# A change to a kernel

A Trainium2 kernel in raw Bass. Each change is traced through the code before it is run; then its result is given, and at the end why.

## The inputs

From the reference program:

~~~python
kernel_name = 'mk_adaln_ffn_d1_seqx_r2_7ba202'
~~~

The reference program's inputs, by name, type and shape:

~~~text
x: float32 [8, 512, 512]
cond_8: float32 [8, 8]
L0_cond_W_base: float32 [512, 512]
L0_cond_b_base: float32 [512]
L0_cond_As: float32 [8, 16, 512]
L0_cond_Bs: float32 [8, 512, 16]
L0_ffn_w1: float32 [8, 512, 256]
L0_ffn_b1: float32 [8, 256]
L0_ffn_w2: float32 [8, 256, 512]
L0_ffn_b2: float32 [8, 512]
L0_ffn_centroids: float32 [8, 512]
L0_ffn_w_route: float32 [8, 512]
~~~

## The kernel

This version passes the check below. Parts that the changes do not touch are left out, as marked.

~~~python
from contextlib import ExitStack
import concourse.bass as bass
from concourse import mybir
P = 128
F32 = mybir.dt.float32
F32R = mybir.dt.float32r
BF16 = mybir.dt.bfloat16
FP16 = mybir.dt.float16
I32 = mybir.dt.int32
ALU = mybir.AluOpType
ACT = mybir.ActivationFunctionType
AX_X = mybir.AxisListType.X
IDENT, TRI, IOTA, TOKEN = 0, P, 2 * P, 3 * P
SCALING = 2.0
NORM_EPS = 1e-12
def wait(eng, sem, value):
    if isinstance(value, int) and value <= 0:
        return
    eng.wait_ge(sem, value)
def wait_before(eng, met, sem, value):
    if not isinstance(value, int):
        value = eng.to_reg(value)
    eng.wait_ge(*met)
    eng.wait_ge(sem, value)
def adaln_moe(nc, xT, x, consts, cond, base_wT, base_w, base_b, base_bT, lora_a, lora_b, lora_bT, weights, b1, b2, centroids, w_route, out):
    T, D = x.shape
    B = cond.shape[1]
    E = w_route.shape[0]
    F = b1.shape[1] // E * P
    KC, FC = D // P, F // P
    NT = T // P
    TB = NT // B
    SLOTS = 2 * P
    ROW = D + E
    WCOLS = weights.shape[1]
    W2_AT = WCOLS // 2
    WCH = WCOLS // NT
    LIST = NT
    E2 = 2 * E
    assert TB == 4 and KC == 4 and FC == 2 and WCH == D
    xc_rows = nc.dram_tensor("xc_rows", (T, ROW), F32, kind="Internal").ap()
    xc_tiles = xc_rows.rearrange("(n p) d -> p n d", p=P)
    with ExitStack() as ctx:
        def sb(stack, name, shape, dt):
            return stack.enter_context(nc.sbuf_tensor(name, shape, dt))
        def ps(stack, name, shape, dt=F32):
            return stack.enter_context(nc.psum_tensor(name, shape, dt))
        def sem(name):
            return ctx.enter_context(nc.semaphore(name))
        setup = ExitStack()
        sb(setup, "setup_at", [P, WCOLS - 4352], F32)
        base_nat = sb(setup, "base_nat", [P, KC, D], F32)
        b_nat = sb(setup, "b_nat", [P, KC, P], F32)
        bias_nat = sb(setup, "bias_nat", [P, KC, P], F32)
        router = sb(setup, "router", [E2, D], F32)
# ... lines 56 to 59 left out
        routerT = sb(setup, "routerT", [P, KC, E2], F32)
# ... lines 61 to 66 left out
        ident = sb(ctx, "ident", [P, P], F32)
# ... lines 68 to 91 left out
        bias = sb(one, "bias", [P, D], F32)
        squares = sb(one, "squares", [P, D], BF16)
        cond_sb = sb(one, "cond_sb", [P, B], F32)
        router_base = sb(one, "router_base", [P, KC, E2], F32)
        router_b = sb(one, "router_b", [P, E2], F32)
        router_wb = sb(one, "router_wb", [P, E2], F32)
        router_bias = sb(one, "router_bias", [P, E2], F32)
# ... lines 99 to 125 left out
        ps_scores = ps(one, "ps_scores", [P, TB, 2, E2])
        ps_rank = ps(one, "ps_rank", [P, TB + 1, E])
        ps_router = ps(one, "ps_router", [P, KC, E2])
        ps_list = ps(one, "ps_list", [P, E, LIST])
        one.close()
        two = ExitStack()
# ... lines 132 to 139 left out
        b2_sb = sb(two, "b2_sb", [P, E, D], F32)
        gate_table = sb(two, "gate_table", [P, E * LIST + 4, E], F32)
        gate_now = sb(two, "gate_now", [P, 2], F32)
        gather_ix = [sb(two, f"gather_ix{a}", [P, 1], I32) for a in range(2)]
        scatter_ix = [sb(two, f"scatter_ix{a}", [P, 1], I32) for a in range(2)]
        ps_rows = ps(two, "ps_rows", [P, 2, KC, P])
        ps_hid = ps(two, "ps_hid", [P, FC, D])
        ps_y = ps(two, "ps_y", [P, 2, D])
        two.close()
        lora_in = sem("lora_in")
        small_in = sem("small_in")
        base_in = sem("base_in")
        b1_in = sem("b1_in")
        router_in = sem("router_in")
        nat_in = sem("nat_in")
        x_loaded = [sem(f"x_loaded{i}") for i in range(2)]
        w_loaded = [sem(f"w_loaded{i}") for i in range(2)]
        out_init = sem("out_init")
        setup_step = sem("setup_step")
        a_split = sem("a_split")
        c_sum = sem("c_sum")
        c_root = sem("c_root")
        router_made = sem("router_made")
        router_kept = sem("router_kept")
        router_weighed = sem("router_weighed")
        router_merged = sem("router_merged")
        router_step = sem("router_step")
        x_hi_done = sem("x_hi_done")
# ... lines 168 to 176 left out
        linear_done = sem("linear_done")
# ... lines 178 to 181 left out
        scored = sem("scored")
# ... lines 183 to 204 left out
        scattered = [sem(f"scattered{a}") for a in range(2)]
# ... lines 206 to 216 left out
        LORA = 3 * 16
        SMALL = 3 * 16
        ROUTER = 3 * 16
        NAT = 3 * 16
        ROUTE, GATE, SLOT, SCORES = 6, 4, 6, 2
        block = ctx.enter_context(nc.Block())
        def over_batches(eng, batch):
            batch(0, 0, False)
            batch(1, 1, False)
            with eng.Fori(2, B - 1) as b:
                batch(b, 2, False)
            batch(B - 1, 2, True)
        def weigh(eng, b):
            wait(eng, lora_done, b * KC)
            wait(eng, wb_lo_done, b)
            eng.tensor_tensor(wb[:], b_sb[:], cond_sb[:, bass.ds(b, 1)].to_broadcast([P, D]), ALU.mult)\
                .then_inc(wb_done, 1)
        def wb_low(eng, b):
            wait(eng, wb_hi_done, b + 1)
            eng.tensor_tensor(wb_lo[:], wb[:], wb_hi[:].bitcast(F32), ALU.subtract).then_inc(wb_lo_done, 1)
        def over_tiles(eng, stage, started):
            eng.wait_ge(starts_step, started)
            first = 0
            for e in range(E):
                last = eng.value_load(starts[0:1, e + 1:e + 2], min_val=0, max_val=LIST // 2 * (e + 1) - 2) + 2
                stage(first, e, e - 1)
                with eng.Fori(first + 1, last) as g:
                    stage(g, e, e)
                first = last
            return first
        @block.sync
        def _(sp):
            def load(dst, src, semaphore):
                sp.dma_start(dst, src).then_inc(semaphore, 16)
            def x_tile(n):
                return xT[bass.ds(n * P, P), :].rearrange("p (k t) -> p k t", k=KC)
            def load_weights(b, half):
                wait(sp, w_hi_done, (b - 1) * TB + 2 * half + 2)
                at = bass.ds((b * TB + 2 * half) * WCH, 2 * WCH)
                sp.dma_start(w_raw[:, at], weights[:, at]).then_inc(w_loaded[half], 16)
            chunks = "p (k o) -> p k o"
            load(a_raw[:], lora_a, lora_in)
            load(b_sb[:], lora_b, lora_in)
            load(cond_sb[:], cond, lora_in)
            load(x_in[0][:], x_tile(0), x_loaded[0])
            load(router[0:E, :], centroids, router_in)
            load(base_sb[:], base_wT.rearrange(chunks, k=KC), base_in)
            load(router[E:E2, :], w_route, router_in)
            load(ident[:], consts[:, IDENT:IDENT + P], router_in)
            load(b_nat[:], lora_bT.rearrange(chunks, k=KC), nat_in)
            load(bias_col[:], base_bT, nat_in)
            load(base_nat[:], base_w.rearrange(chunks, k=KC), nat_in)
            load(bias[:], base_b.partition_broadcast(P), base_in)
            load(x_in[1][:], x_tile(1), x_loaded[1])
            load_weights(0, 0)
            load(iota_f[:], consts[:, IOTA:IOTA + P], small_in)
            load(tri_f[:], consts[:, TRI:TRI + P], small_in)
            load(token_f[:], consts[:, TOKEN:TOKEN + NT], small_in)
            load(b1_sb[:], b1, b1_in)
            sp.sem_inc(gates_stored, 16)
            sp.wait_ge(x_lo_done, 1)
            load(x_in[0][:], x_tile(2), x_loaded[0])
            def batch(b, before, last):
                for t in range(TB):
                    n = b * TB + t
                    if not (last and t >= TB - 3):
                        wait(sp, x_lo_done, n + 2)
                        load(x_in[(t + 3) % 2][:], x_tile(n + 3), x_loaded[(t + 3) % 2])
                    if not (last and t >= TB - 2):
                        sp.dma_start(out[bass.ds(n * P, P), :], x[bass.ds(n * P, P), :]).then_inc(out_init, 16)
                    if t == 0:
                        load_weights(b, 1)
                    if t == 2 and not last:
                        load_weights(b + 1, 0)
                    wait(sp, xc_done, n + 1)
                    sp.dma_start(xc_rows[bass.ds(n * P, P), 0:D], xc[t % 2][:]).then_inc(xc_stored[t % 2], 16)
                    if t == 3 and before:
                        store_gates(b - 1)
            def store_gates(b):
                wait(sp, gate_step, (b + 1) * GATE)
                sp.dma_start(xc_tiles[:, bass.ds(b * TB, TB), D:ROW], gates[:]).then_inc(gates_stored, 16)
            over_batches(sp, batch)
            store_gates(B - 1)
            sp.wait_ge(list_summed, B + 1)
            for i in range(2):
                sp.wait_ge(xc_stored[i], 16 * (NT // 2))
            load(b2_sb[:], b2.rearrange("e d -> (e d)").partition_broadcast(P).rearrange("p (e d) -> p e d", e=E), b2_in)
        @block.gpsimd
        def _(pool):
            def x_low(n, t):
                wait(pool, x_hi_done, n + 1)
                pool.tensor_tensor(x_lo[t % 2][:], x_in[t % 2][:], x_hi[t % 2][:].bitcast(F32), ALU.subtract)\
                    .then_inc(x_lo_done, 1)
            x_low(0, 0)
            for a in range(2):
                at = slice((NT - 2 + a) * P, (NT - 1 + a) * P)
                pool.dma_start(out[at, :], x[at, :]).then_inc(scattered[a], 16)
            def batch(b, before, last):
                for t in range(TB):
                    n = b * TB + t
                    if t == 0 and not last:
                        weigh(pool, b + 1)
                    if not (last and t == TB - 1):
                        x_low(n + 1, t + 1)
                    if t == 0 and not last:
                        wb_low(pool, b + 1)
                    wait(pool, w_hi_done, n + 1)
                    at = bass.ds(n * WCH, WCH)
                    pool.tensor_tensor(w_lo[:, at], w_raw[:, at], w_hi[:, at].bitcast(F32), ALU.subtract)\
                        .then_inc(w_lo_done, 1)
            over_batches(pool, batch)
            pool.wait_ge(tiles_step, 3)
            pool.memset(starts[:, 0:1], -2).then_inc(starts_step, 1)
            for e in range(E):
                pool.wait_ge(starts_step, e + 1)
                pool.tensor_tensor(starts[:, e + 1:e + 2], starts[:, e:e + 1], tiles_i[:, e:e + 1], ALU.add)\
                    .then_inc(starts_step, 1)
            met = (list_ready, E)
            def gather(g, a):
                wait(pool, rows_turned, 2 * g + a - 1)
                wait(pool, gate_kept, 2 * g + a - 1)
                pool.tensor_copy(gather_ix[a][:], lists[:, bass.ds(2 * g + a, 1)]).then_inc(gather_ix_done, 1)
                wait_before(pool, met, gather_ix_done, 2 * g + a + 1)
                pool.indirect_dma_start(rows[a][:], None, xc_rows,
                                        bass.IndirectOffsetOnAxis(ap=gather_ix[a][:, 0:1], axis=0))\
                    .then_inc(gathered[a], 16)
            def scatter(g, a):
                pool.tensor_copy(scatter_ix[a][:], lists[:, bass.ds(2 * g + a, 1)]).then_inc(scatter_ix_done, 1)
                pool.wait_ge(y_scaled, 2 * g + a + 3)
                wait_before(pool, met, scatter_ix_done, 2 * g + a + 1)
                pool.indirect_dma_start(out, bass.IndirectOffsetOnAxis(ap=scatter_ix[a][:, 0:1], axis=0),
                                        y_out[a][:], None, compute_op=ALU.add).then_inc(scattered[a], 16)
            def scattered_before(g):
                for a in range(2):
                    pool.wait_ge(scattered[a], 16 * (g + 1))
            for i in range(2):
                pool.wait_ge(xc_stored[i], 16 * (NT // 2))
            pool.wait_ge(gates_stored, 16 * (B + 1))
            pool.wait_ge(out_init, 16 * (NT - 2))
            pool.wait_ge(list_ready, E)
            for g in range(2):
                for a in range(2):
                    gather(g, a)
            def stage(g, e, e_before):
                for a in range(2):
                    gather(g + 2, a)
                if not isinstance(g, int):
                    scattered_before(g - 1)
                    for a in range(2):
                        scatter(g - 1, a)
            g = over_tiles(pool, stage, E + 1)
            scattered_before(g - 1)
            for a in range(2):
                scatter(g - 1, a)
            scattered_before(g)
            for a in range(2):
                pool.wait_ge(gathered[a], 16 * (g + 2))
        @block.scalar
        def _(act):
            act.wait_ge(lora_in, LORA)
            act.activation(a_hi[:], a_raw[:], ACT.Copy).then_inc(a_split, 1)
            def x_high(n, t):
                wait(act, x_loaded[t % 2], (n // 2 + 1) * 16 if isinstance(n, int) else (n - t) * 8 + (t // 2 + 1) * 16)
                wait(act, linear_done, n - 1)
                act.activation(x_hi[t % 2][:], x_in[t % 2][:], ACT.Copy).then_inc(x_hi_done, 1)
            def wb_high(b):
                wait(act, wb_done, b + 1)
                act.activation(wb_hi[:], wb[:], ACT.Copy).then_inc(wb_hi_done, 1)
            def merged_high(b, k):
                wait(act, merged_done, b * KC + k + 1)
                if k < KC - 1:
                    wait(act, merged_used, (b - 1) * (KC - 1) + k + 1)
                else:
                    wait(act, linear_done, b * TB)
                act.activation(merged_hi[:, k, :], merged[:, k % 3, :], ACT.Copy).then_inc(merged_hi_done, 1)
            def square(n, t, b):
                wait(act, xc_done, n + 1)
                wait(act, squares_done, n)
                if t == 0:
                    wait(act, norms_done, b)
                act.activation(squares[:], xc[t % 2][:], ACT.Square, accum_out=sumsq[:, t:t + 1])\
                    .then_inc(squares_done, 1)
            def root(b):
                wait(act, squares_done, TB * (b + 1))
                act.activation(norms[:], sumsq[:], ACT.Sqrt).then_inc(norms_done, 1)
            def power(b):
                wait(act, route_step, b * ROUTE + 6)
                act.activation(powers[:], shifted[:], ACT.Exp).then_inc(powers_done, 1)
            wb_high(0)
            x_high(0, 0)
            act.wait_ge(router_in, ROUTER)
            act.activation(squares[0:E, :], router[0:E, :], ACT.Square, accum_out=c_norm[:, 0:1]).then_inc(c_sum, 1)
            act.wait_ge(c_sum, 1)
            act.activation(c_norm[:, 1:2], c_norm[:, 0:1], ACT.Sqrt).then_inc(c_root, 1)
            for k in range(KC):
                merged_high(0, k)
            def batch(b, before, last):
                for t in range(TB):
                    n = b * TB + t
                    if t == 0 and not last:
                        wb_high(b + 1)
                    if not (last and t == TB - 1):
                        x_high(n + 1, t + 1)
                    if t == TB - 1 and not last:
                        merged_high(b + 1, 0)
                        merged_high(b + 1, 1)
                    if before or t >= 1:
                        square(n - 1, (t - 1) % TB, b)
                    if t == 0 and before:
                        root(b - 1)
                    if t == TB - 1 and not last:
                        merged_high(b + 1, 2)
                    wait(act, w_loaded[t // 2], b * 16 + 16)
                    at = bass.ds(n * WCH, WCH)
                    act.activation(w_hi[:, at], w_raw[:, at], ACT.Copy).then_inc(w_hi_done, 1)
                    if t == 1 and before:
                        power(b - 1)
                    if t == TB - 1 and not last:
                        merged_high(b + 1, 3)
            over_batches(act, batch)
# ... lines 437 to 439 left out
            def gelu(g, f, e):
                wait(act, up_done, 2 * g + f + 1)
                wait(act, h_lo_done, 2 * g)
                act.activation(hid[:, f, :], ps_hid[:, f, 0:SLOTS], ACT.Gelu, bias=b1_sb[:, e * FC + f:e * FC + f + 1])\
                    .then_inc(gelu_done, 1)
            def gathered_high(g, a):
                wait(act, rows_turned, 2 * g + a + 1)
                wait(act, up_done, 2 * g)
                act.activation(g_hi[:, :, a * P:(a + 1) * P], ps_rows[:, a, :, :], ACT.Copy).then_inc(g_hi_done, 1)
            def hidden_high(g, a):
                wait(act, gelu_done, 2 * g + 2)
                wait(act, down_done, 2 * g - 1 + a if not isinstance(g, int) else (2 * g - 1 + a if g else 0))
                act.activation(h_hi[:, :, a * P:(a + 1) * P], hid[:, :, a * P:(a + 1) * P], ACT.Copy)\
                    .then_inc(h_hi_done, 1)
            def scale(g, a):
                act.wait_ge(y_biased, 2 * g + a + 3)
                act.wait_ge(scattered[a], 16 * (g + 1))
                act.activation(y_out[a][:], y_raw[a][:], ACT.Identity, scale=gate_now[:, a:a + 1])\
                    .then_inc(y_scaled, 1)
# ... lines 459 to 462 left out
            def stage(g, e, e_before):
                for f in range(FC):
                    gelu(g, f, e)
                for a in range(2):
                    gathered_high(g + 1, a)
                for a in range(2):
                    hidden_high(g, a)
                if not isinstance(g, int):
                    for a in range(2):
                        scale(g - 1, a)
# ... lines 473 to 476 left out
        def _(vec):
            def stepper(semaphore, start):
                count = [0]
                def step(instruction):
                    instruction.then_inc(semaphore, 1)
                    count[0] += 1
                    vec.wait_ge(semaphore, start + count[0])
                return step
# ... lines 485 to 490 left out
            step(vec.memset(lists[:], 0))
            def merge(b, k):
                wait(vec, lora_done, b * KC + k + 1)
                wait(vec, merged_lo_done, (b - 1) * KC + k + 1 if k < KC - 1 else b * KC + 1)
                vec.tensor_tensor(merged[:, k % 3, :], ps_wb[k % 2][:], base_sb[:, k, :], ALU.add).then_inc(merged_done, 1)
            def merged_low(b, k):
                wait(vec, merged_hi_done, b * KC + k + 1)
                vec.tensor_tensor(merged_lo[:, k, :], merged[:, k % 3, :], merged_hi[:, k, :].bitcast(F32), ALU.subtract)\
                    .then_inc(merged_lo_done, 1)
            def linear_out(n, t):
                wait(vec, linear_done, n + 1)
                wait(vec, squares_done, n - 1)
                wait(vec, xc_stored[t % 2], n // 2 * 16 if isinstance(n, int) else (n - t) * 8 + t // 2 * 16)
                vec.tensor_tensor(xc[t % 2][:], ps_xc[t % 2][:], bias[:], ALU.add).then_inc(xc_done, 1)
            def keep_scores(b):
                step = stepper(scores_step, b * SCORES)
                wait(vec, scored, TB * (b + 1))
                step(vec.tensor_tensor(scores[:], ps_scores[:, :, 0, :],
                                       router_bias[:].unsqueeze(1).to_broadcast([P, TB, E2]), ALU.add))
                step(vec.tensor_tensor(scores[:], scores[:], ps_scores[:, :, 1, :], ALU.add))
            def weigh_router(b):
                wait(vec, router_merged, b)
                vec.tensor_scalar(router_wb[:], router_b[:], cond_sb[:, bass.ds(b, 1)], None, ALU.mult)\
                    .then_inc(router_weighed, 1)
            def split_router(b):
                step = stepper(router_step, b * 3)
                wait(vec, router_merged, b + 1)
                wait(vec, scored, b * TB)
                step(vec.tensor_tensor(router_x[:], ps_router[:], router_base[:], ALU.add))
                step(vec.tensor_copy(router_split[:, :, 0, :], router_x[:]))
                step(vec.tensor_tensor(router_split[:, :, 1, :], router_x[:],
                                       router_split[:, :, 0, :].bitcast(F32), ALU.subtract))
            def norm(b):
                step = stepper(route_step, b * ROUTE)
                wait(vec, norms_done, b + 1)
                step(vec.tensor_scalar(inv_norm[:], norms[:], NORM_EPS, None, ALU.max))
                step(vec.reciprocal(inv_norm[:], inv_norm[:]))
            def choose(b):
                step = stepper(route_step, b * ROUTE + 2)
                step(vec.tensor_tensor(logits[:], scores[:, :, 0:E],
                                       inv_norm[:].unsqueeze(2).to_broadcast([P, TB, E]), ALU.mult))
                vec.tensor_tensor(logits[:], logits[:], scores[:, :, E:E2], ALU.add).then_inc(route_step, 1)
                wait_before(vec, (small_in, SMALL), route_step, b * ROUTE + 4)
                for t in range(TB):
                    last = vec.max(top[:, t, :], logits[:, t, :])
                step = stepper(route_step, b * ROUTE + 4)
                step(last)
                wait(vec, ranked, b)
                vec.tensor_tensor(mask[:, 0:TB, :], logits[:], top[:, :, 1:2].to_broadcast([P, TB, E]), ALU.is_ge)\
                    .then_inc(mask_done, 1)
                step(vec.tensor_tensor(shifted[:], logits[:], top[:, :, 0:1].to_broadcast([P, TB, E]), ALU.subtract))
                vec.wait_ge(mask_done, b + 1)
            def gate(b):
                step = stepper(gate_step, b * GATE)
                wait(vec, powers_done, b + 1)
                step(vec.tensor_tensor(powers[:], powers[:], mask[:, 0:TB, :], ALU.mult))
                step(vec.tensor_reduce(total[:], powers[:], AX_X, ALU.add))
                step(vec.reciprocal(total[:], total[:]))
                wait(vec, gates_stored, 16 * (b + 1))
                step(vec.tensor_tensor(gates[:], powers[:], total[:].unsqueeze(2).to_broadcast([P, TB, E]), ALU.mult))
            def base_slots(b):
                step = stepper(slot_step, b * SLOT)
                at = bass.ds(b * TB, TB)
                step(vec.tensor_tensor(rev_chosen[:], rev[:, at].unsqueeze(2).to_broadcast([P, TB, E]),
                                       mask[:, 0:TB, :], ALU.mult))
                step(vec.tensor_tensor(slot_base[:], rev[:, at].unsqueeze(2).to_broadcast([P, TB, E]),
                                       rev_chosen[:], ALU.subtract))
                step(vec.tensor_tensor(slot_base[:], slot_base[:],
                                       chosen_sum[:].unsqueeze(1).to_broadcast([P, TB, E]), ALU.add))
            def slots(b):
                step = stepper(slot_step, b * SLOT + 3)
                wait(vec, ranked, b + 1)
                wait(vec, row_hot_done, b * TB)
                step(vec.tensor_tensor(slot[:], ps_rank[:, 0:TB, :], slot_base[:], ALU.add))
                step(vec.tensor_scalar(slot_row[:], slot[:], P - 1, None, ALU.bitwise_and))
                step(vec.tensor_scalar(slot_col[:], slot[:], P.bit_length() - 1, None, ALU.logical_shift_right))
                vec.tensor_tensor(chosen_sum[:], chosen_sum[:], ps_rank[:, TB, :], ALU.add).then_inc(chosen_summed, 1)
                vec.wait_ge(chosen_summed, b + 1)
            def row_one_hot(b, t):
                wait(vec, slot_step, b * SLOT + 6)
                wait(vec, listed, b)
                vec.tensor_tensor(row_hot[:, t, :, :], iota_h[:].unsqueeze(1).to_broadcast([P, E, P]),
                                  slot_row[:, t, :].unsqueeze(2).to_broadcast([P, E, P]), ALU.is_equal)\
                    .then_inc(row_hot_done, 1)
            def col_one_hot(b):
                wait(vec, listed, b)
                vec.tensor_tensor(col_hot[:].rearrange("p t e c -> p (t e) c"),
                                  iota_h[:, 0:LIST].unsqueeze(1).to_broadcast([P, TB * E, LIST]),
                                  slot_col[:].rearrange("p t e -> p (t e)").unsqueeze(2).to_broadcast([P, TB * E, LIST]),
                                  ALU.is_equal).then_inc(col_hot_done, 1)
            def col_times_token(b, t):
                wait(vec, col_hot_done, b * (TB + 1) + 1)
                vec.tensor_scalar(col_hot[:, t, :, :], col_hot[:, t, :, :], token_f[:, bass.ds(b * TB + t, 1)], None,
                                  ALU.mult).then_inc(col_hot_done, 1)
            def sum_lists(b):
                wait(vec, listed, b + 1)
                wait(vec, list_summed, b + 1)
                vec.tensor_tensor(list_sums[:], list_sums[:], ps_list[:], ALU.add).then_inc(list_summed, 1)
            vec.sem_inc(list_summed, 1)
            vec.wait_ge(lora_in, LORA)
            step(vec.tensor_scalar(cond_sb[:], cond_sb[:], SCALING, None, ALU.mult))
            weigh(vec, 0)
            wb_low(vec, 0)
            vec.wait_ge(a_split, 1)
            vec.tensor_tensor(a_lo[:], a_raw[:], a_hi[:].bitcast(F32), ALU.subtract).then_inc(setup_step, 1)
            vec.wait_ge(base_in, 32)
            merge(0, 0)
            merge(0, 1)
            vec.wait_ge(c_root, 1)
            step = stepper(setup_step, 7)
            step(vec.tensor_scalar(c_norm[:, 2:3], c_norm[:, 1:2], NORM_EPS, None, ALU.max))
            step(vec.reciprocal(c_norm[:, 3:4], c_norm[:, 2:3]))
            step(vec.tensor_scalar(router[0:E, :], router[0:E, :], c_norm[:, 3:4], None, ALU.mult))
            vec.wait_ge(nat_in, NAT)
            step(vec.tensor_copy(bias_nat[:], bias_col[:].unsqueeze(2).to_broadcast([P, KC, P])))
            merged_low(0, 0)
            merge(0, 2)
            vec.wait_ge(router_made, 1)
            vec.tensor_copy(routerT[:], ps_scores[:, :, 0, :]).then_inc(router_kept, 1)
            merged_low(0, 1)
            merge(0, 3)
            vec.wait_ge(router_made, 2)
            vec.tensor_copy(router_b[:], ps_rank[:, 0:2, :].rearrange("p a e -> p (a e)")).then_inc(router_kept, 1)
            vec.wait_ge(router_kept, 2)
            weigh_router(0)
            merged_low(0, 2)
            vec.wait_ge(router_made, 3)
            vec.tensor_copy(router_bias[:], ps_list[:, 0, 0:E2]).then_inc(router_kept, 1)
            merged_low(0, 3)
            vec.wait_ge(router_made, 4)
            vec.tensor_copy(router_base[:], ps_router[:]).then_inc(router_kept, 1)
            vec.wait_ge(router_kept, 4)
            split_router(0)
            vec.wait_ge(small_in, SMALL)
            step(vec.tensor_copy(tri[:], tri_f[:]))
            step(vec.tensor_copy(iota_h[:], iota_f[:]))
            step(vec.tensor_scalar(rev[:], token_f[:], -1.0, float(T // 2 - 1), ALU.mult, ALU.add))
            def batch(b, before, last):
                for t in range(TB):
                    n = b * TB + t
                    if t == 0 and not last:
                        weigh_router(b + 1)
                    if t == 1 and before == 2:
                        sum_lists(b - 2)
                    if t == 1 and not last:
                        merge(b + 1, 0)
                    if t == 1 and before:
                        norm(b - 1)
                        choose(b - 1)
                        base_slots(b - 1)
                    if t == 2 and not last:
                        merge(b + 1, 1)
                    if t == TB - 1 and not last:
                        merged_low(b + 1, 0)
                        merged_low(b + 1, 1)
                    linear_out(n, t)
                    if t == 1 and before:
                        slots(b - 1)
                    if t == 2 and before:
                        col_one_hot(b - 1)
                        gate(b - 1)
                        for i in range(TB):
                            col_times_token(b - 1, i)
                    if t == 2 and not last:
                        merge(b + 1, 2)
                    if t == 2 and before:
                        row_one_hot(b - 1, 0)
                    if t == TB - 1 and not last:
                        merge(b + 1, TB - 1)
                        merged_low(b + 1, 2)
                        merged_low(b + 1, 3)
                    if t == TB - 1:
                        keep_scores(b)
                        if not last:
                            split_router(b + 1)
                        if before:
                            for i in range(1, TB):
                                row_one_hot(b - 1, i)
            over_batches(vec, batch)
            norm(B - 1)
            choose(B - 1)
            base_slots(B - 1)
            slots(B - 1)
            sum_lists(B - 2)
            col_one_hot(B - 1)
            for t in range(TB):
                col_times_token(B - 1, t)
            for t in range(TB):
                row_one_hot(B - 1, t)
            gate(B - 1)
            step = stepper(tiles_step, 0)
            step(vec.tensor_scalar(tiles_i[:], chosen_sum[:], float(SLOTS - 1), None, ALU.add))
            step(vec.tensor_scalar(tiles_i[:], tiles_i[:], SLOTS.bit_length() - 1, None, ALU.logical_shift_right))
            step(vec.tensor_scalar(tiles_i[:], tiles_i[:], 2.0, None, ALU.max))
            sum_lists(B - 1)
            vec.wait_ge(list_summed, B + 1)
            vec.wait_ge(starts_step, E + 1)
# ... lines 688 to 693 left out
            def gathered_low(g, a):
                wait(vec, g_hi_done, 2 * g + a + 1)
                vec.tensor_tensor(g_lo[:, :, a * P:(a + 1) * P], ps_rows[:, a, :, :],
                                  g_hi[:, :, a * P:(a + 1) * P].bitcast(F32), ALU.subtract).then_inc(g_lo_done, 1)
                vec.wait_ge(gathered[a], 16 * (g + 1))
                vec.tensor_copy(gate_table[:, bass.ds(2 * g + a, 1), :], rows[a][:, D:ROW].unsqueeze(1))\
                    .then_inc(gate_kept, 1)
            def hidden_low(g, a):
                wait(vec, h_hi_done, 2 * g + a + 1)
                half = slice(a * P, (a + 1) * P)
                vec.tensor_tensor(h_lo[:, :, half], hid[:, :, half], h_hi[:, :, half].bitcast(F32), ALU.subtract)\
                    .then_inc(h_lo_done, 1)
            def add_bias(g, a, e):
                vec.wait_ge(y_scaled, 2 * g + a + 1)
                vec.tensor_copy(gate_now[:, a:a + 1], gate_table[:, bass.ds(2 * g + a, 1), e])
                vec.wait_ge(down_done, 2 * g + a + 1)
                vec.tensor_tensor(y_raw[a][:], ps_y[:, a, :], b2_sb[:, e, :], ALU.add).then_inc(y_biased, 1)
# ... lines 711 to 713 left out
            def stage(g, e, e_before):
                for a in range(2):
                    gathered_low(g + 1, a)
                for a in range(2):
                    hidden_low(g, a)
                if not isinstance(g, int):
                    for a in range(2):
                        add_bias(g - 1, a, e_before)
# ... lines 722 to 725 left out
        def _(pe):
            def split_product(dst, sta, mov, start, stop):
                pe.matmul(dst, sta[0], mov[0], start=start, stop=False)
                pe.matmul(dst, sta[0], mov[1], start=False, stop=False)
                return pe.matmul(dst, sta[1], mov[0], start=False, stop=stop)
            def adapters(b, k):
                if k == 0:
                    wait(pe, wb_lo_done, b + 1)
                wait(pe, merged_done, b * KC + k - 1)
                cols = slice(k * P, (k + 1) * P)
                split_product(ps_wb[k % 2][:], (a_hi[:, cols], a_lo[:, cols]), (wb_hi[:], wb_lo[:]), True, True)\
                    .then_inc(lora_done, 1)
            def linear(n, b, t):
                wait(pe, x_lo_done, n + 1)
                wait(pe, xc_done, n - 1)
                for k in range(KC):
                    if t == 0:
                        wait(pe, merged_lo_done, b * KC + k + 1)
                    last = split_product(ps_xc[t % 2][:], (x_hi[t % 2][:, k, :], x_lo[t % 2][:, k, :]),
                                         (merged_hi[:, k, :], merged_lo[:, k, :]), k == 0, k == KC - 1)
                    if t == TB - 1 and k < KC - 1:
                        last.then_inc(merged_used, 1)
                last.then_inc(linear_done, 1)
            def score(n, b, t):
                wait(pe, x_lo_done, n + 1)
                if t == 0:
                    wait(pe, router_step, (b + 1) * 3)
                    wait(pe, scores_step, b * SCORES)
                for k in range(KC):
                    pe.matmul(ps_scores[:, t, :, :], x_hi[t % 2][:, k, :], router_split[:, k, :, :],
                              start=(k == 0), stop=False)
                    last = pe.matmul(ps_scores[:, t, 0, :], x_lo[t % 2][:, k, :], router_split[:, k, 0, :],
                                     start=False, stop=(k == KC - 1))
                last.then_inc(scored, 1)
            def merge_router(b):
                wait(pe, router_weighed, b + 1)
                wait(pe, router_step, b * 3)
                for k in range(KC):
                    last = pe.matmul(ps_router[:, k, :], a_raw[:, k * P:(k + 1) * P], router_wb[:], start=True, stop=True)
                last.then_inc(router_merged, 1)
            def rank_tokens(b):
                wait(pe, mask_done, b + 1)
                wait(pe, chosen_summed, b)
                pe.matmul(ps_rank[:], tri[:], mask[:], start=True, stop=False)
                for i in range(1, TB + 1):
                    last = pe.matmul(ps_rank[:, i:TB + 1, :], ones[:], mask[:, 0:TB + 1 - i, :],
                                     start=False, stop=(i == TB))
                last.then_inc(ranked, 1)
            def make_lists(b):
                wait(pe, row_hot_done, (b + 1) * TB)
                wait(pe, col_hot_done, (b + 1) * (TB + 1))
                wait(pe, list_summed, b + 1)
                for e in range(E):
                    for t in range(TB):
                        last = pe.matmul(ps_list[:, e, :], row_hot[:, t, e, :], col_hot[:, t, e, :],
                                         start=(t == 0), stop=(t == TB - 1))
                last.then_inc(listed, 1)
            pe.wait_ge(setup_step, 7)
            adapters(0, 0)
            adapters(0, 1)
            pe.wait_ge(setup_step, 10)
            for k in range(KC):
                last = pe.transpose(ps_scores[:, k, 0, :], router[:, k * P:(k + 1) * P], ident[0:E2, 0:E2])
            last.then_inc(router_made, 1)
            adapters(0, 2)
            pe.wait_ge(router_kept, 1)
            pe.wait_ge(nat_in, NAT)
            for k in range(KC):
                last = pe.matmul(ps_rank[:, 0:2, :].rearrange("p a e -> p (a e)"), b_nat[:, k, :], routerT[:, k, :],
                                 start=(k == 0), stop=(k == KC - 1))
            last.then_inc(router_made, 1)
            adapters(0, 3)
            pe.wait_ge(setup_step, 11)
            for k in range(KC):
                last = pe.matmul(ps_list[:, 0, 0:E2], bias_nat[:, k, :], routerT[:, k, :],
                                 start=(k == 0), stop=(k == KC - 1))
            last.then_inc(router_made, 1)
            for c in range(KC):
                for k in range(KC):
                    last = pe.matmul(ps_router[:, c, :], base_nat[:, k, c * P:(c + 1) * P], routerT[:, k, :],
                                     start=(k == 0), stop=(k == KC - 1))
            last.then_inc(router_made, 1)
            pe.wait_ge(router_kept, 4)
            merge_router(0)
            def batch(b, before, last):
                for t in range(TB):
                    n = b * TB + t
                    score(n, b, t)
                    linear(n, b, t)
                    if t < 3 and not last:
                        adapters(b + 1, t)
                    if t == 2 and not last:
                        adapters(b + 1, 3)
                    if t == 0 and before == 2:
                        make_lists(b - 2)
                    if t == 1 and not last:
                        merge_router(b + 1)
                    if t == 1 and before:
                        rank_tokens(b - 1)
            over_batches(pe, batch)
            make_lists(B - 2)
            rank_tokens(B - 1)
            make_lists(B - 1)
            pe.wait_ge(list_summed, B + 1)
            def turn_rows(g, a):
                pe.wait_ge(gathered[a], 16 * (g + 1))
                wait(pe, g_lo_done, 2 * g + a - 1)
                for k in range(KC):
                    last = pe.transpose(ps_rows[:, a, k, :], rows[a][:, k * P:(k + 1) * P], ident[:])
                last.then_inc(rows_turned, 1)
            def up(g, e):
                wait(pe, g_lo_done, 2 * g + 2)
                for f in range(FC):
                    wait(pe, gelu_done, 2 * g - 1 + f if not isinstance(g, int) or g else 0)
                    for k in range(KC):
                        at = e * KC * F + k * F + f * P
                        last = split_product(ps_hid[:, f, 0:SLOTS], (w_hi[:, at:at + P], w_lo[:, at:at + P]),
                                             (g_hi[:, k, :], g_lo[:, k, :]), k == 0, k == KC - 1)
                    last.then_inc(up_done, 1)
            def down(g, a, e):
                pe.wait_ge(h_lo_done, 2 * g + a + 1)
                pe.wait_ge(y_biased, 2 * g + a + 1)
                half = slice(a * P, (a + 1) * P)
                for f in range(FC):
                    at = W2_AT + e * FC * D + f * D
                    last = split_product(ps_y[:, a, :], (h_hi[:, f, half], h_lo[:, f, half]),
                                         (w_hi[:, at:at + D], w_lo[:, at:at + D]), f == 0, f == FC - 1)
                last.then_inc(down_done, 1)
            for a in range(2):
                turn_rows(0, a)
            def stage(g, e, e_before):
                up(g, e)
                for a in range(2):
                    turn_rows(g + 1, a)
                if not isinstance(g, int):
                    for a in range(2):
                        down(g - 1, a, e_before)
# ... lines 863 to 865 left out
def kernel(**inputs):
# ... lines 867 to 870 left out
    Bn, S, D = x.shape
    T = Bn * S
# ... lines 873 to 877 left out
    E, _, F = w1.shape
    rank = a_mat.shape[1]
    KC, FC, NT = D // P, F // P, T // P
# ... lines 881 to 907 left out
    for name, a in arrays.items():
        a = np.ascontiguousarray(a)
        feeds[f"in_{name}"] = a
        args.append(nc.dram_tensor(f"in_{name}", a.shape, mybir.dt.from_np(a.dtype), kind="ExternalInput").ap())
    out = nc.dram_tensor("out_0", (T, D), F32, kind="ExternalOutput").ap()
# ... lines 913 to 916 left out
~~~

## The check

Each version is built for the chip and then run in the instruction-level simulator with its race detector on. The run must end, and the outputs must be finite and agree with the reference within bounds. A version can fail by a data race, a semaphore race, a deadlock, NaN or inf, wrong values, a read of memory that it has not written, or a refusal by the build. The simulator fills memory that was never written with NaN and refuses most reads of bytes that still belong to an earlier tile.

## Change 1, to the kernel above

~~~diff
--- before.py
+++ after.py
@@ -149,6 +149,7 @@
         lora_in = sem("lora_in")
         small_in = sem("small_in")
         base_in = sem("base_in")
+        bias_in = sem("bias_in")
         b1_in = sem("b1_in")
         router_in = sem("router_in")
         nat_in = sem("nat_in")
@@ -261,12 +262,12 @@
             load(x_in[0][:], x_tile(0), x_loaded[0])
             load(router[0:E, :], centroids, router_in)
             load(base_sb[:], base_wT.rearrange(chunks, k=KC), base_in)
+            load(bias[:], base_b.partition_broadcast(P), bias_in)
             load(router[E:E2, :], w_route, router_in)
             load(ident[:], consts[:, IDENT:IDENT + P], router_in)
             load(b_nat[:], lora_bT.rearrange(chunks, k=KC), nat_in)
             load(bias_col[:], base_bT, nat_in)
             load(base_nat[:], base_w.rearrange(chunks, k=KC), nat_in)
-            load(bias[:], base_b.partition_broadcast(P), base_in)
             load(x_in[1][:], x_tile(1), x_loaded[1])
             load_weights(0, 0)
             load(iota_f[:], consts[:, IOTA:IOTA + P], small_in)
@@ -308,9 +309,6 @@
                 pool.tensor_tensor(x_lo[t % 2][:], x_in[t % 2][:], x_hi[t % 2][:].bitcast(F32), ALU.subtract)\
                     .then_inc(x_lo_done, 1)
             x_low(0, 0)
-            for a in range(2):
-                at = slice((NT - 2 + a) * P, (NT - 1 + a) * P)
-                pool.dma_start(out[at, :], x[at, :]).then_inc(scattered[a], 16)
             def batch(b, before, last):
                 for t in range(TB):
                     n = b * TB + t
@@ -324,6 +322,9 @@
                     at = bass.ds(n * WCH, WCH)
                     pool.tensor_tensor(w_lo[:, at], w_raw[:, at], w_hi[:, at].bitcast(F32), ALU.subtract)\
                         .then_inc(w_lo_done, 1)
+                    if t < 2 and last:
+                        at = slice((NT - 2 + t) * P, (NT - 1 + t) * P)
+                        pool.dma_start(out[at, :], x[at, :]).then_inc(scattered[t], 16)
             over_batches(pool, batch)
             pool.wait_ge(tiles_step, 3)
             pool.memset(starts[:, 0:1], -2).then_inc(starts_step, 1)
@@ -378,6 +379,7 @@
             def x_high(n, t):
                 wait(act, x_loaded[t % 2], (n // 2 + 1) * 16 if isinstance(n, int) else (n - t) * 8 + (t // 2 + 1) * 16)
                 wait(act, linear_done, n - 1)
+                wait(act, scored, n - 1)
                 act.activation(x_hi[t % 2][:], x_in[t % 2][:], ACT.Copy).then_inc(x_hi_done, 1)
             def wb_high(b):
                 wait(act, wb_done, b + 1)
@@ -404,12 +406,12 @@
                 act.activation(powers[:], shifted[:], ACT.Exp).then_inc(powers_done, 1)
             wb_high(0)
             x_high(0, 0)
+            for k in range(KC):
+                merged_high(0, k)
             act.wait_ge(router_in, ROUTER)
             act.activation(squares[0:E, :], router[0:E, :], ACT.Square, accum_out=c_norm[:, 0:1]).then_inc(c_sum, 1)
             act.wait_ge(c_sum, 1)
             act.activation(c_norm[:, 1:2], c_norm[:, 0:1], ACT.Sqrt).then_inc(c_root, 1)
-            for k in range(KC):
-                merged_high(0, k)
             def batch(b, before, last):
                 for t in range(TB):
                     n = b * TB + t
@@ -593,9 +595,15 @@
             wb_low(vec, 0)
             vec.wait_ge(a_split, 1)
             vec.tensor_tensor(a_lo[:], a_raw[:], a_hi[:].bitcast(F32), ALU.subtract).then_inc(setup_step, 1)
-            vec.wait_ge(base_in, 32)
+            vec.wait_ge(base_in, 16)
             merge(0, 0)
             merge(0, 1)
+            merged_low(0, 0)
+            merge(0, 2)
+            merged_low(0, 1)
+            merge(0, 3)
+            merged_low(0, 2)
+            merged_low(0, 3)
             vec.wait_ge(c_root, 1)
             step = stepper(setup_step, 7)
             step(vec.tensor_scalar(c_norm[:, 2:3], c_norm[:, 1:2], NORM_EPS, None, ALU.max))
@@ -603,69 +611,73 @@
             step(vec.tensor_scalar(router[0:E, :], router[0:E, :], c_norm[:, 3:4], None, ALU.mult))
             vec.wait_ge(nat_in, NAT)
             step(vec.tensor_copy(bias_nat[:], bias_col[:].unsqueeze(2).to_broadcast([P, KC, P])))
-            merged_low(0, 0)
-            merge(0, 2)
-            vec.wait_ge(router_made, 1)
-            vec.tensor_copy(routerT[:], ps_scores[:, :, 0, :]).then_inc(router_kept, 1)
-            merged_low(0, 1)
-            merge(0, 3)
-            vec.wait_ge(router_made, 2)
-            vec.tensor_copy(router_b[:], ps_rank[:, 0:2, :].rearrange("p a e -> p (a e)")).then_inc(router_kept, 1)
-            vec.wait_ge(router_kept, 2)
-            weigh_router(0)
-            merged_low(0, 2)
-            vec.wait_ge(router_made, 3)
-            vec.tensor_copy(router_bias[:], ps_list[:, 0, 0:E2]).then_inc(router_kept, 1)
-            merged_low(0, 3)
-            vec.wait_ge(router_made, 4)
-            vec.tensor_copy(router_base[:], ps_router[:]).then_inc(router_kept, 1)
-            vec.wait_ge(router_kept, 4)
-            split_router(0)
             vec.wait_ge(small_in, SMALL)
             step(vec.tensor_copy(tri[:], tri_f[:]))
             step(vec.tensor_copy(iota_h[:], iota_f[:]))
             step(vec.tensor_scalar(rev[:], token_f[:], -1.0, float(T // 2 - 1), ALU.mult, ALU.add))
+            vec.wait_ge(bias_in, 16)
+            def set_up_router():
+                vec.wait_ge(router_made, 1)
+                vec.tensor_copy(routerT[:], ps_scores[:, :, 0, :]).then_inc(router_kept, 1)
+                vec.wait_ge(router_made, 2)
+                vec.tensor_copy(router_b[:], ps_rank[:, 0:2, :].rearrange("p a e -> p (a e)")).then_inc(router_kept, 1)
+                vec.wait_ge(router_kept, 2)
+                weigh_router(0)
+                vec.wait_ge(router_made, 3)
+                vec.tensor_copy(router_bias[:], ps_list[:, 0, 0:E2]).then_inc(router_kept, 1)
+                vec.wait_ge(router_made, 4)
+                vec.tensor_copy(router_base[:], ps_router[:]).then_inc(router_kept, 1)
+                vec.wait_ge(router_kept, 4)
+                split_router(0)
             def batch(b, before, last):
-                for t in range(TB):
-                    n = b * TB + t
-                    if t == 0 and not last:
-                        weigh_router(b + 1)
-                    if t == 1 and before == 2:
-                        sum_lists(b - 2)
-                    if t == 1 and not last:
-                        merge(b + 1, 0)
-                    if t == 1 and before:
-                        norm(b - 1)
-                        choose(b - 1)
-                        base_slots(b - 1)
-                    if t == 2 and not last:
-                        merge(b + 1, 1)
-                    if t == TB - 1 and not last:
-                        merged_low(b + 1, 0)
-                        merged_low(b + 1, 1)
-                    linear_out(n, t)
-                    if t == 1 and before:
-                        slots(b - 1)
-                    if t == 2 and before:
-                        col_one_hot(b - 1)
-                        gate(b - 1)
-                        for i in range(TB):
-                            col_times_token(b - 1, i)
-                    if t == 2 and not last:
-                        merge(b + 1, 2)
-                    if t == 2 and before:
-                        row_one_hot(b - 1, 0)
-                    if t == TB - 1 and not last:
-                        merge(b + 1, TB - 1)
-                        merged_low(b + 1, 2)
-                        merged_low(b + 1, 3)
-                    if t == TB - 1:
-                        keep_scores(b)
-                        if not last:
-                            split_router(b + 1)
-                        if before:
-                            for i in range(1, TB):
-                                row_one_hot(b - 1, i)
+                if not before:
+                    set_up_router()
+                if not last:
+                    weigh_router(b + 1)
+                if before == 2:
+                    row_one_hot(b - 2, 0)
+                    row_one_hot(b - 2, 1)
+                linear_out(b * TB, 0)
+                if before == 2:
+                    row_one_hot(b - 2, 2)
+                if before == 2:
+                    row_one_hot(b - 2, 3)
+                if not last:
+                    merge(b + 1, 0)
+                if before:
+                    norm(b - 1)
+                    choose(b - 1)
+                    base_slots(b - 1)
+                linear_out(b * TB + 1, 1)
+                if before:
+                    slots(b - 1)
+                if not last:
+                    merge(b + 1, 1)
+                if before:
+                    gate(b - 1)
+                if before == 2:
+                    sum_lists(b - 2)
+                if before:
+                    col_one_hot(b - 1)
+                linear_out(b * TB + 2, 2)
+                if not last:
+                    merge(b + 1, 2)
+                if before:
+                    for i in range(TB):
+                        col_times_token(b - 1, i)
+                keep_scores(b)
+                if not last:
+                    split_router(b + 1)
+                    merged_low(b + 1, 0)
+                    merged_low(b + 1, 1)
+                    merge(b + 1, 3)
+                    merged_low(b + 1, 2)
+                linear_out(b * TB + 3, 3)
+                if not last:
+                    merged_low(b + 1, 3)
+                elif before:
+                    for i in range(TB):
+                        row_one_hot(b - 1, i)
             over_batches(vec, batch)
             norm(B - 1)
             choose(B - 1)
@@ -780,44 +792,48 @@
                         last = pe.matmul(ps_list[:, e, :], row_hot[:, t, e, :], col_hot[:, t, e, :],
                                          start=(t == 0), stop=(t == TB - 1))
                 last.then_inc(listed, 1)
+            def set_up_router():
+                pe.wait_ge(setup_step, 10)
+                for k in range(KC):
+                    last = pe.transpose(ps_scores[:, k, 0, :], router[:, k * P:(k + 1) * P], ident[0:E2, 0:E2])
+                last.then_inc(router_made, 1)
+                pe.wait_ge(router_kept, 1)
+                pe.wait_ge(nat_in, NAT)
+                for k in range(KC):
+                    last = pe.matmul(ps_rank[:, 0:2, :].rearrange("p a e -> p (a e)"), b_nat[:, k, :], routerT[:, k, :],
+                                     start=(k == 0), stop=(k == KC - 1))
+                last.then_inc(router_made, 1)
+                pe.wait_ge(setup_step, 11)
+                for k in range(KC):
+                    last = pe.matmul(ps_list[:, 0, 0:E2], bias_nat[:, k, :], routerT[:, k, :],
+                                     start=(k == 0), stop=(k == KC - 1))
+                last.then_inc(router_made, 1)
+                for c in range(KC):
+                    for k in range(KC):
+                        last = pe.matmul(ps_router[:, c, :], base_nat[:, k, c * P:(c + 1) * P], routerT[:, k, :],
+                                         start=(k == 0), stop=(k == KC - 1))
+                last.then_inc(router_made, 1)
+                pe.wait_ge(router_kept, 4)
+                merge_router(0)
             pe.wait_ge(setup_step, 7)
-            adapters(0, 0)
-            adapters(0, 1)
-            pe.wait_ge(setup_step, 10)
             for k in range(KC):
-                last = pe.transpose(ps_scores[:, k, 0, :], router[:, k * P:(k + 1) * P], ident[0:E2, 0:E2])
-            last.then_inc(router_made, 1)
-            adapters(0, 2)
-            pe.wait_ge(router_kept, 1)
-            pe.wait_ge(nat_in, NAT)
-            for k in range(KC):
-                last = pe.matmul(ps_rank[:, 0:2, :].rearrange("p a e -> p (a e)"), b_nat[:, k, :], routerT[:, k, :],
-                                 start=(k == 0), stop=(k == KC - 1))
-            last.then_inc(router_made, 1)
-            adapters(0, 3)
-            pe.wait_ge(setup_step, 11)
-            for k in range(KC):
-                last = pe.matmul(ps_list[:, 0, 0:E2], bias_nat[:, k, :], routerT[:, k, :],
-                                 start=(k == 0), stop=(k == KC - 1))
-            last.then_inc(router_made, 1)
-            for c in range(KC):
-                for k in range(KC):
-                    last = pe.matmul(ps_router[:, c, :], base_nat[:, k, c * P:(c + 1) * P], routerT[:, k, :],
-                                     start=(k == 0), stop=(k == KC - 1))
-            last.then_inc(router_made, 1)
-            pe.wait_ge(router_kept, 4)
-            merge_router(0)
+                adapters(0, k)
             def batch(b, before, last):
                 for t in range(TB):
                     n = b * TB + t
-                    score(n, b, t)
+                    if t == 2 and before == 2:
+                        make_lists(b - 2)
+                    if t:
+                        score(n, b, t)
                     linear(n, b, t)
+                    if t == 0 and not before:
+                        set_up_router()
+                    if t == 0:
+                        score(n, b, t)
                     if t < 3 and not last:
                         adapters(b + 1, t)
                     if t == 2 and not last:
                         adapters(b + 1, 3)
-                    if t == 0 and before == 2:
-                        make_lists(b - 2)
                     if t == 1 and not last:
                         merge_router(b + 1)
                     if t == 1 and before:
~~~

### Trace

1. Hunks in order.
 - New semaphore `bias_in`. The `bias` load moves forward on `sp` and increments it, so `base_in` keeps one load.
 - The two pool DMAs into `out` rows of tiles NT-2 and NT-1 move into the last batch, t = 0 and 1.
 - `x_high` gains `wait(act, scored, n - 1)`.
 - ACT runs `merged_high(0, k)` before the `c_norm` work.
 - Vector waits `base_in` 16, does all of merge/merged_low for batch 0, then the steps, then `bias_in`. The router copies become `set_up_router`, run first in batch 0.
 - Vector `batch` is rewritten: `row_one_hot` for b-2 comes one batch later, `gate` and `keep_scores` come earlier.
 - PE: four adapters first, `set_up_router` after `linear(0)`, `score` after `linear` at t = 0, and `make_lists(b - 2)` at the head of t = 2.

2. Do the load counts match? Only `base_sb` now increments `base_in`: 16, and the wait is 16. `bias` is one DMA on `bias_in`, waited at 16 before `batch`. Its only printed reader is `linear_out`, which comes later. The full 16 is what says data has landed. Closed.

3. Pool DMAs. Can a scatter-add reach `out` before them? Each still adds 16 to `scattered[a]` exactly once. In the first loop trip, g = 1, `scattered_before(0)` waits both at 16 before any scatter. The direct copies on `sp` cover tiles 0..NT-3 and are awaited by `out_init, 16 * (NT - 2)`. `scale(0, a)` also waits 16. The totals are unchanged.

4. Setup on vector and PE. `setup_step` reaches 7 at `a_lo`. PE runs adapters 0..3: `adapters(0, 2)` waits `merged_done` 1, `adapters(0, 3)` waits 2. Vector: merge 0, merge 1, low 0 (needs `merged_hi_done` 1, next on ACT after `x_high(0, 0)`), merge 2, low 1, merge 3 (`merged_lo_done` >= 1, so slot 0 is free), low 2, low 3. ACT's `merged_high(0, 3)` waits `merged_done` 4, which merge 3 gives without needing `c_root`. Vector waits `c_root` only afterwards, so there is no cycle. Steps 8, 9, 10 (router), 11 (`bias_nat`) keep their numbers.

5. `set_up_router`. PE: `linear(0)` needs `merged_lo_done` 1..4, all given. Then it transposes (made 1), vector keeps (1), PE `ps_rank` (made 2), vector keeps (2) and weighs, PE `ps_list` (3) and `ps_router` (4), vector keeps 3 and 4, and PE `merge_router(0)` waits kept 4 and weighed 1. `split_router(0)` waits merged 1 and gives `router_step` 3, which `score(0)` waits for. Does vector need `linear_out(0)` first? No, it comes after. ACT at `x_high(2)` waits scored 1, which comes from this chain, and nothing in the chain needs ACT beyond `c_root`.

6. Are the setup tensors still intact this late? They lie behind a pad of `WCOLS - 4352` columns; what aliases them is in left-out lines. `E = NT / 4` follows from WCH = D, KC = 4 and FC = 2. If the region is a weight buffer, as the pad suggests, its last 4352 columns are the last 8.5 tiles. Those are written by ACT, pool or a DMA gated on `w_hi_done`, after ACT's `x_high` waits on `linear_done` and `scored`, hence after PE's setup. Nothing printed contradicts this.

7. `x_hi` reuse. With `linear` before `score` at t = 0, does `linear_done` still cover the score? At n = 4b+2, x_high overwrites the slot of tile 4b. It waits `linear_done` 4b+1 and now `scored` 4b+1, so score(4b) has finished. `x_lo` follows through `x_hi_done`. This is the hazard that the reorder opens, and the new wait closes it.

8. Middle trip, vector batch b with before = 2.
 - `weigh_router(b+1)`: `router_merged` b+1, already given.
 - `row_one_hot(b-2, i)`: `slot_step` (b-2)*6+6, `listed` b-2, both from batch b-1.
 - `linear_out(4b)`: `squares_done` 4b-1, from ACT's t = 3 of the previous batch.
 - `merge(b+1, 0)`: adapters at PE t = 0, after score(4b), which needs `scores_step` 2b and `router_step` 3(b+1). Both come from the previous vector batch.
 - `norm`: `root(b-1)` after square(4b-1), which needs `xc_done` 4b. Given.
 - `slots(b-1)`: `row_hot_done` 4(b-1). Rows through b-2 give exactly that. `slot_row` is not overwritten before its readers. Ranked b: PE t = 1 after `mask_done` b.
 - `gate(b-1)`: `powers_done` b. ACT's t = 1 needs x_high(4b+2), square(4b) with `xc_done` 4b+1, and the weights; no later vector work. `gates_stored` 16b: one initial plus b-1 stores. Matches.

9. `sum_lists(b-2)` waits `listed` b-1. PE reaches `make_lists(b-2)` at t = 2 needing `row_hot_done` 4(b-1), `col_hot_done` 5(b-1) and `list_summed` b-1. The last is 1 + (b-2) sums, given in batch b-1. `linear(4b+1)` needs `xc_done` 4b. `merge_router(b+1)` needs `router_weighed` b+2. All precede `sum_lists`. `col_one_hot(b-1)` then waits `listed` b-1, so `col_hot` is free.

10. `keep_scores(b)` before `linear_out(4b+3)`: is there a cycle? It needs score(4b+3), so x tile 4b+3 (loaded at sp t = 0), x_high with `linear_done` and `scored` 4b+2, and adapters(b+1, 2) and (b+1, 3) with `merged_done` 4(b+1)+1 and +2, from merges 0 and 1. All are earlier. Next, `merged_low(b+1, 0)` needs `merged_high`, which waits `merged_used` 3b+1 from `linear(4b+3)`. That linear needs only `xc_done` 4b+2. `merged_high(b+1, 2)` sits behind square(4b+2), which needs `xc_done` 4b+3 from linear_out(4b+2). Given. `merged_low(b+1, 3)` needs `linear_done` 4b+4 and comes after. No cycle.

11. Is `merged_lo` overwritten while PE reads it? Chunks 0..2 are gated by `merged_used` on the last matmul of each chunk, chunk 3 by `linear_done` (b+1)*4. Matmuls complete in program order. Closed. `split_router(b+1)` waits `scored` 4(b+1), so `router_split` is free.

12. First and last trips. Batches 0 and 1 issue no rows; batch 2 issues rows of 0. Batch B-1 issues rows of B-3, then, through `elif before`, rows of B-2 with `listed` B-2 from PE's t = 2. The tail's `slots(B-1)` waits 4(B-1) rows: exactly issued. `sum_lists(B-2)` gets `listed` B-1 from the tail's `make_lists(B-2)`, whose row and column counts are reached.

13. PSUM: `keep_scores` reads `ps_scores` after every score of the batch, and the next score waits `scores_step`. `ps_xc[0]` at linear(4b) waits `xc_done` 4b-1, which covers linear_out(4b-2). `ps_list` and `ps_rank` keep their `list_summed` and `chosen_summed` guards.

14. Weighing: no fault found. The riskiest new access is the `x_hi` overwrite after the swapped `linear`/`score`, closed by `wait(act, scored, n - 1)`. Residual doubt is the left-out allocation under the setup tensors. The forecast is a pass.

Verdict before the run: it passes the check (chance of passing: 88 in 100).

### Result

The version passed the check.

## Why change 1 passed

A near version failed with a data race:

~~~text
RaceCondition: Single-core race (core 0)
WRITE(x_hi0) without proper synchronization with prior op READ(x_hi0) which is PE instruction #57, but this WRITE is only synchronized with PE instructions through #56.
Prior Instruction I-5197 :  PE Matmult wait:S[router_step]>=3 out=[dt.float32@ps_scores_set:[[128, 128], [1, 32]]] in=[dt.float32r@router_split_set:[[128, 128], [1, 32]], dt.float32r@x_hi0_set:[[512, 128], [1, 128]]] start_tensor_calc=True stop_tensor_calc=False tile_size=(128, 128) tile_position=(0, 0) 
[cut]
~~~

From that version to this one (the hunks that bear on the fault; 9 others are left out):

~~~diff
--- before.py
+++ after.py
@@ -379,4 +380,5 @@
                 wait(act, x_loaded[t % 2], (n // 2 + 1) * 16 if isinstance(n, int) else (n - t) * 8 + (t // 2 + 1) * 16)
                 wait(act, linear_done, n - 1)
+                wait(act, scored, n - 1)
                 act.activation(x_hi[t % 2][:], x_in[t % 2][:], ACT.Copy).then_inc(x_hi_done, 1)
             def wb_high(b):
@@ -822,4 +827,6 @@
                         score(n, b, t)
                     linear(n, b, t)
+                    if t == 0 and not before:
+                        set_up_router()
                     if t == 0:
                         score(n, b, t)
~~~

The place most easily broken is the reuse of `x_hi`. At t = 0 PE now runs `linear` before `score`, so `linear_done` no longer says that the score has read `x_hi[0]`. The line that keeps it right is `wait(act, scored, n - 1)` in `x_high`. For n = 2 it waits for `scored` 1, which `score(0)` raises.

The near version already had this order, but not that wait. Its message blames a WRITE of `x_hi0` against PE instruction #57, ordered only through #56. Counting that version's PE instructions from 1: 12 adapter matmuls, 4 transposes, 4 + 4 + 16 for `ps_rank`, `ps_list` and `ps_router`, 4 in `merge_router(0)`, then 12 in `linear(0)`, making 56. So #57 is the first matmul of `score(0)`, as its `router_step>=3` wait and `router_split` operand confirm. The message does not print the write; likely it is `x_high(2)`.

In the original kernel `score` stood before `linear`. The Trainium skill's TensorE page says that matmuls complete in program order, so `linear_done` covered both. The rule comes from the code and message: the overwrite needs a semaphore raised by or after the last reader. `x_lo` is covered through `x_hi_done`.

The trace in hindsight. The forecast was right. Step 7 decided it: it found the hazard opened by the swap and the added wait that closes it. The recounted waits of steps 4, 5 and 7 to 13 agree with the code, including `scored` 4b+1 at tile 4b+2, `gates_stored` 16b and `row_hot_done` 4(b-1). Step 6 rests on left-out allocation lines, and step 4's start value of 7 for `setup_step` rests partly on left-out lines. The pass settles both doubts for the simulator only; no chip run is shown.

To carry over. When a change swaps two readers of a double buffer on TensorE, check that the overwriter waits on a semaphore raised by or after the reader that now comes last, since completion in program order covers only earlier matmuls.
